# A change to a kernel

A Trainium2 kernel in raw Bass. Each change is traced through the code before it is run; then its result is given, and at the end why.

## The inputs

The reference program's inputs, by name, type and shape:

~~~text
x: float32 [128, 64, 384]
adj: float32 [128, 64, 64]
L0_gnn_Wl: float32 [2, 384, 384]
L0_gnn_bl: float32 [2, 384]
L0_gnn_Ws: float32 [2, 384, 384]
L0_gnn_bs: float32 [2, 384]
L0_gnn_Wr: float32 [2, 384, 384]
L0_gnn_br: float32 [2, 384]
L0_gnn_ln_w: float32 [2, 384]
L0_gnn_ln_b: float32 [2, 384]
L1_gnn_W_left: float32 [2, 384, 384]
L1_gnn_W_right: float32 [2, 384, 384]
L1_gnn_W_lin: float32 [2, 384, 384]
L1_gnn_b_lin: float32 [2, 384]
L1_gnn_ln_a: float32 [2, 384]
L1_gnn_ln_b: float32 [2, 384]
L2_gnn_Wq: float32 [384, 384]
L2_gnn_Wk: float32 [384, 384]
L2_gnn_Wv: float32 [384, 384]
L2_gnn_bv: float32 [384]
L2_gnn_Wo: float32 [384, 384]
L2_gnn_bo: float32 [384]
L3_gnn_Wq: float32 [384, 384]
L3_gnn_bq: float32 [384]
L3_gnn_Wk: float32 [384, 384]
L3_gnn_bk: float32 [384]
L3_gnn_Wv: float32 [384, 384]
L3_gnn_bv: float32 [384]
L3_gnn_beta: float32 []
~~~

## The kernel

This version passes the check below. Parts that the changes do not touch are left out, as marked.

~~~python
from contextlib import ExitStack
import concourse.bass as bass
# ... lines 3 to 9 stand in the diff
P = 128
S = 64
D = 384
KC = D // P
T = 4
R = T * P
GRAPHS = R // S
H = 12
HD = D // H
HP = P // HD
# ... lines 20 to 26 stand in the diff
SLOT = [0, 1, 2, 3, 4, 5, 6, 7, 8, 0, 1, 2, 3, 4, 5, 6, 0, 1, 2]
LOADED_BY = [9, 15, 19, 19]
class Steps:
    def __init__(self, eng, sem, per_body):
        self.eng, self.sem, self.per_body = eng, sem, per_body
    def begin(self, i):
        self.base, self.k = i * self.per_body, 0
    def mark(self, ins):
        self.k += 1
        ins.then_inc(self.sem, 1)
        return self.base + self.k
    def after(self, ins):
        self.eng.wait_ge(self.sem, self.mark(ins))
    def end(self):
        assert self.k == self.per_body, (self.k, self.per_body)
# ... lines 42 to 52 left out
def split_weights(sh, eng, part, first, end):
    for k in range(first, end):
        if part == "hi":
            eng.wait_ge(sh.w_in[k % 2], 16 * (k // 2 + 1))
            eng.tensor_copy(sh.whi[SLOT[k]][:, :, :], sh.stage[k % 2][:, :, :]).then_inc(sh.whi_done, 1)
# ... lines 58 to 66 left out
def rows_pass(nc, sh, groups, layer, first_weight, x_in, x_out, adj_d, adjt_d, vec_d):
    iters = groups // 2
    soft = layer == 0
    nvec = 5 if soft else 3
# ... lines 71 to 78 stand in the diff
    at_start = 3 if soft else 0
    def weights_of_slot(i, s):
        if not (isinstance(i, int) and i == 0):
            return 0, 0
        first = weight_from + at_start + 2 * s
        return min(first, weight_end), min(first + 2, weight_end)
    with ExitStack() as ctx:
        tag = f"l{layer}_"
        def sb(name, shape, dt=F32):
            return ctx.enter_context(nc.sbuf_tensor(tag + name, shape, dt))
        def sem(name):
            return ctx.enter_context(nc.semaphore(tag + name))
# ... lines 91 to 111 stand in the diff
        fstats = sb("fstats", [P, T, 6])
        faggr = sb("faggr", [P, T, 2])
        ring = [ctx.enter_context(nc.psum_tensor(f"{tag}ring{k}", [P, 512], F32)) for k in range(RING)]
        scores = [ctx.enter_context(nc.psum_tensor(f"{tag}scores{k}", [P, 512], F32)) for k in range(2)]
        cbank = [ctx.enter_context(nc.psum_tensor(f"{tag}ctx{k}", [P, 512], F32)) for k in range(2)]
        DIAG = small[:, 11, :]
        NMX, ZS, DENS, REC, VAR, RSTD, AA, BB = (small[:, k, :] for k in range(8))
        FV, FR, FB = (small[:, k, :] for k in range(8, 11))
        vec_in = sem("vec_in")
        x_loaded = [sem(f"x_loaded{a}") for a in "ab"]
        adj_loaded = [sem(f"adj_loaded{a}") for a in "ab"]
# ... lines 123 to 128 stand in the diff
        u_done = sem("u_done")
        mx_done = sem("mx_done")
        e_done = sem("e_done")
        ml_done = sem("ml_done")
        ml_evac = sem("ml_evac")
        v_done = sem("v_done")
        v_evac = sem("v_evac")
        et_done = sem("et_done")
        d_done = sem("d_done")
        c_done = sem("c_done")
        c_evac = sem("c_evac")
        v_ready = sem("v_ready")
        pow_done = sem("pow_done")
        mx_steps = sem("mx_steps")
        z0_done = sem("z0_done")
        z_done = sem("z_done")
        mask_done = sem("mask_done")
        fv_ready = sem("fv_ready")
        fpow_done = sem("fpow_done")
        x_used = sem("x_used")
        y_done = sem("y_done")
        dve_steps = sem("dve_steps")
        final_steps = sem("final_steps")
        pool_steps = sem("pool_steps")
        block = ctx.enter_context(nc.Block())
        @block.sync
        def _(sync):
# ... lines 156 to 166 stand in the diff
            for l in range(2):
                for k in range(nvec):
                    sync.dma_start(vec[:, l, k, :], vec_d[l][k]).then_inc(vec_in, 16)
            load_weights(sh, sync, weight_from + 2, weight_end)
# ... lines 171 to 177 stand in the diff
                    sync.wait_ge(y_done, 2 * i + a + 1)
                    sync.dma_start(x_out[2 * i + a], z[a][:, :, :]).then_inc(stored[a], 16)
            in_turns(sync, iters, body)
            for a in range(2):
                sync.wait_ge(stored[a], 16 * iters)
        @block.tensor
        def _(pe):
            def transposes(n, a, src_x, i, freed=None, first=0):
# ... lines 186 to 189 left out
                src = x[a] if src_x else z[a]
                for c in range(KC):
                    if freed is not None:
                        pe.wait_ge(freed, first + c + 1)
                    for t in range(T):
                        mm = nc.tensor.transpose(ring[c][:, t * P:(t + 1) * P], src[:, t, c * P:(c + 1) * P], sh.ident[:, :])
# ... lines 196 to 229 stand in the diff
                    if k >= RING:
                        pe.wait_ge(v_evac, NPROJ * n + k - RING + 1)
# ... lines 232 to 240 stand in the diff
                    transposes(n + 1, 1 - a, s in (0, 3), i + (s == 3), v_evac, NPROJ * (n + 1) - RING)
                context(n)
            def slot_masked(n, i, s, a, last):
                w0 = first_weight + 3 * (s // 2)
                pe.wait_ge(hi_done, KC * (n + 1))
                for k in range(2 * KC):
# ... lines 247 to 251 left out
                    for j, (hh, ww, c) in enumerate(terms):
                        if k == 0 and hh is hlo:
                            pe.wait_ge(lo_done, KC * n + c + 1)
                        mm = nc.tensor.matmul(ring[k % RING][:, :], ww[:, c, m * P:(m + 1) * P], hh[:, c, :],
                                              start=(j == 0), stop=(j == len(terms) - 1))
                    mm.then_inc(ml_done, 1)
                def free(k):
                    pe.wait_ge(c_evac, T * n)
                    if k >= 2:
                        pe.wait_ge(v_evac, NPROJ * n + k - 1)
                values(n, w0 + 2, range(0, 2), lambda k: cbank[k % 2], free)
                pe.wait_ge(ml_evac, 2 * KC * (n + 1))
# ... lines 264 to 280 stand in the diff
                    n = 4 * i + s
                    if s in (0, 2):
                        pe.wait_ge(sh.w_ready, first_weight + 3 * (s // 2 + 1))
                    (slot_soft if soft else slot_masked)(n, i, s, s % 2, last)
            in_turns(pe, iters, body)
        @block.scalar
        def _(act):
            def chunks(n, s, a, from_x):
                for c in range(KC):
                    act.wait_ge(t_done, KC * n + c + 1)
# ... lines 291 to 298 stand in the diff
                    act.wait_ge(z0_done, n)
                    nc.scalar.activation(craw[:, t, :], cbank[t % 2][:, 0:DV], ACT.Copy).then_inc(c_evac, 1)
            def body(i, last):
                for s in range(4):
                    n, a = 4 * i + s, s % 2
                    if soft:
                        act.wait_ge(mx_done, n + 1)
# ... lines 306 to 312 stand in the diff
                        for k in range(2 * KC):
                            act.wait_ge(ml_done, 2 * KC * n + k + 1)
                            act.wait_ge(u_done, n)
# ... lines 316 to 350 stand in the diff
                for t in range(T):
# ... lines 352 to 358 stand in the diff
                steps.after(ins)
                between()
                for t in range(T):
                    ins = nc.vector.bn_aggr(aggr[:, t, :], stats[:, t, :])
                steps.after(ins)
            def normalise(n, last):
# ... lines 365 to 373 left out
                if soft:
                    nc.vector.tensor_scalar(VAR, VAR, 1e-12, None, ALU.add).then_inc(v_ready, 1)
# ... lines 376 to 378 left out
                    steps.after(nc.vector.tensor_tensor(AA, RSTD, REC, ALU.mult))
                else:
                    nc.vector.tensor_scalar(VAR, VAR, float(D) / (D - 1), None, ALU.mult).then_inc(v_ready, 1)
                    dve.wait_ge(pow_done, n + 1)
# ... lines 383 to 390 stand in the diff
                    ins = nc.vector.tensor_scalar(z[a][:, t, :], craw[:, t, 0:D], AA[:, t:t + 1], BB[:, t:t + 1],
                                                  ALU.mult, ALU.add)
                ins.then_inc(z0_done, 1)
            def final_sum(n, g, a):
                fsteps.begin(g)
                dve.wait_ge(z_done, n + 1)
                ins = nc.vector.scalar_tensor_tensor(z[a][:, :, :].rearrange("p t d -> p (t d)"),
# ... lines 398 to 400 left out
            def final_stats(n, g, a):
# ... lines 402 to 405 left out
                nc.vector.memset(small[:, 15, :], 0.0)
                for t in range(T):
                    ins = nc.vector.bn_aggr(faggr[:, t, :], fstats[:, t, :])
                fsteps.after(ins)
# ... lines 410 to 434 stand in the diff
            def body(i, last):
                steps.begin(i)
                for s in range(4):
                    n, l, a = 4 * i + s, s // 2, s % 2
                    if soft:
# ... lines 440 to 443 left out
                        values_out(n, l, [6], lambda k: ring[k % RING])
                        final_step(1, i, s)
                        values_out(n, l, [7], lambda k: ring[k % RING])
# ... lines 447 to 464 stand in the diff
                        final_step(1, i, s)
                        values_out(n, l, range(0, 2), lambda k: cbank[k % 2])
                        final_step(2, i, s)
# ... lines 468 to 487 stand in the diff
                step(4 * iters - 1, groups - 1, 1)
        @block.gpsimd
        def _(pool):
            steps = Steps(pool, pool_steps, 4)
            def low_parts(n):
                for c in range(KC):
                    pool.wait_ge(hi_done, KC * n + c + 1)
# ... lines 495 to 501 stand in the diff
            def masks(i, a):
# ... lines 503 to 511 stand in the diff
                    ins = nc.gpsimd.tensor_tensor(mask[a][:, 1, :, :], adjn[a][:, :, :], tri(2), ALU.mult)
                ins.then_inc(mask_done, 1)
            pool.wait_ge(sh.const_in, sh.const_count)
            split_weights(sh, pool, "lo", weight_from, weight_from + at_start)
            low_parts(0)
            pool.wait_ge(vec_in, 16 * 2 * nvec)
            def body(i, last):
                steps.begin(i)
                for s in range(4):
# ... lines 521 to 531 left out
                    nc.gpsimd.tensor_tensor(RSTD, VAR, sh.power[:, 0 if soft else 1, :], ALU.pow).then_inc(pow_done, 1)
                    pool.wait_ge(z0_done, n + 1)
# ... lines 534 to 536 left out
                    nc.gpsimd.tensor_tensor(z[a][:, :, :], z[a][:, :, :], shift, ALU.add).then_inc(z_done, 1)
# ... lines 538 to 540 left out
def heads_pass(nc, sh, groups, layer, first_weight, x_in, x_out, adj_d, rowvec_d, colvec_d, beta_d):
    iters = groups // 2
    project = layer == 2
    nrow = 2 if project else 1
    scale = float(D) ** -0.5 if project else float(HD) ** -0.5
# ... lines 546 to 548 left out
    HO = HD + 1
    with ExitStack() as ctx:
        tag = f"l{layer}_"
        def sb(name, shape, dt=F32):
            return ctx.enter_context(nc.sbuf_tensor(tag + name, shape, dt))
        def sem(name):
            return ctx.enter_context(nc.semaphore(tag + name))
        def bank(name):
            return ctx.enter_context(nc.psum_tensor(tag + name, [P, 512], F32))
        rowvec = sb("rowvec", [P, nrow, D])
        x = [sb(f"x{a}", [P, T, D]) for a in "ab"]
        z = [sb(f"z{a}", [P, T, D]) for a in "ab"]
        hhi = sb("hhi", [P, KC, R], F32R)
        hlo = sb("hlo", [P, KC, R], F32R)
# ... lines 563 to 565 left out
        val = sb("val", [P, GRAPHS, PAIRS, 2, HO])
        prob = sb("prob", [P, KC, T, HP, S])
        probt = [sb(f"probt{k}", [P, PAIRS, P]) for k in range(2)]
        adjp = [sb(f"adjp{a}", [P, T, S]) for a in "ab"]
        mx = sb("mx", [P, KC, T, HP])
        rec = sb("rec", [P, T, H])
        small = sb("small", [P, 4, T])
        stats = sb("stats", [P, T, 6])
        aggr = sb("aggr", [P, T, 2])
# ... lines 575 to 583 left out
            on = sb("on", [P, T, S])
            o = None
        ring = [bank(f"ring{k}") for k in range(2)]
        scores = [bank(f"scores{k}") for k in range(2)]
        pt = [bank(f"pt{k}") for k in range(2)]
        ot = [bank(f"ot{k}") for k in range(2)]
        FV, FR, FB = (small[:, k, :] for k in range(3))
# ... lines 591 to 593 left out
        x_loaded = [sem(f"x_loaded{a}") for a in "ab"]
        adj_loaded = [sem(f"adj_loaded{a}") for a in "ab"]
        stored = [sem(f"stored{a}") for a in "ab"]
        cleared = sem("cleared")
        t_done = sem("t_done")
        hi_done = sem("hi_done")
        lo_done = sem("lo_done")
# ... lines 601 to 603 left out
        v_done = sem("v_done")
        v_evac = sem("v_evac")
# ... lines 606 to 609 left out
        mx_done = sem("mx_done")
        sub_done = sem("sub_done")
        exp_done = sem("exp_done")
        pt_done = sem("pt_done")
        pt_evac = sem("pt_evac")
        o_done = sem("o_done")
        n_done = sem("n_done")
        ot_done = sem("ot_done")
        ohi_done = sem("ohi_done")
        olo_done = sem("olo_done")
        w_done = sem("w_done")
        w_evac = sem("w_evac")
        x_used = sem("x_used")
        fv_ready = sem("fv_ready")
        fpow_done = sem("fpow_done")
        y_done = sem("y_done")
        dve_steps = sem("dve_steps")
        final_steps = sem("final_steps")
        mask_steps = sem("mask_steps")
        block = ctx.enter_context(nc.Block())
        def slots(eng, body):
            def turn(i, last):
                for a in range(2):
                    body(2 * i + a, i, a, isinstance(i, int) and i == 0 and a == 0, last and a == 1)
# ... lines 634 to 638 left out
        def _(sync):
            def load(a, g):
                sync.dma_start(x[a][:, :, :], x_in[g]).then_inc(x_loaded[a], 16)
                for b in range(2):
                    sync.dma_start(adjp[a][S * b:S * b + S, :, :], adj_d[b][g]).then_inc(adj_loaded[a], 16)
            load(0, 0)
            for k in range(nrow):
                sync.dma_start(rowvec[:, k, :], rowvec_d[k]).then_inc(vec_in, 16)
            if not project:
                for k in range(2):
                    sync.dma_start(colvec[:, k, :], colvec_d[k], allow_slow_non_contiguous=True).then_inc(vec_in, 16)
                sync.dma_start(beta[:, :], beta_d).then_inc(vec_in, 16)
            load(1, 1)
            load_weights(sh, sync, weight_from, weight_end)
            def store(n, a):
                sync.wait_ge(y_done, n + 1)
                sync.dma_start(x_out[n], z[a][:, :, :]).then_inc(stored[a], 16)
            def body(n, i, a, first, last):
                if not first:
                    store(n - 1, 1 - a)
                if not (isinstance(i, int) and i == iters - 1):
                    sync.wait_ge(s_evac, UNITS * (n + 1))
                    sync.wait_ge(x_used, n + 1)
                    load(a, n + 2)
            slots(sync, body)
            store(groups - 1, 1)
            for a in range(2):
                sync.wait_ge(stored[a], 16 * iters)
# ... lines 667 to 816 left out
            def high_parts(n, cs):
                for c in cs:
                    act.wait_ge(t_done, KC * n + c + 1)
                    act.wait_ge(v_done, T * n)
                    nc.scalar.activation(hhi[:, c, :], row_banks[c][:, :], ACT.Copy).then_inc(hi_done, 1)
# ... lines 822 to 893 left out
        def _(dve):
# ... lines 895 to 902 left out
            def maxima(n, a, units):
                for k in units:
# ... lines 905 to 909 left out
                    for t in range(2):
                        ins = nc.vector.scalar_tensor_tensor(
# ... lines 912 to 931 left out
            def values_out(n, ts):
                bias = rowvec[:, 0, :].rearrange("p (m q f) -> p m q f", q=2, f=HD)
                for t in ts:
# ... lines 935 to 938 left out
                    for b in range(2):
# ... lines 940 to 942 left out
                        ins = nc.vector.tensor_tensor(val[half, 2 * t + b, :, b, 0:HD], src[half, :, b, :],
# ... lines 944 to 996 left out
            def final_apply(n, a):
                dve.wait_ge(fpow_done, n + 1)
                fsteps.after(nc.vector.scalar_tensor_tensor(FB, aggr[:, :, 0], -1.0, FR, ALU.mult, ALU.mult))
                for t in range(T):
                    ins = nc.vector.tensor_scalar(z[a][:, t, :], z[a][:, t, :], FR[:, t:t + 1], FB[:, t:t + 1],
                                                  ALU.mult, ALU.add)
                ins.then_inc(y_done, 1)
                fsteps.end()
# ... lines 1005 to 1059 left out
        def _(pool):
            def take_off(n, units):
                for k in units:
                    c, u = k // 2, k % 2
                    ts = slice(2 * u, 2 * u + 2)
                    row = prob[:, c, ts, :, :].rearrange("p t h j -> p (t h) j")
                    pool.wait_ge(mx_done, UNITS * n + k + 1)
                    nc.gpsimd.tensor_tensor(row, row, mx[:, c, ts, :].rearrange("p t h -> p (t h)").unsqueeze(2)
                                            .broadcast_to([P, 2 * HP, S]), ALU.subtract)\
                        .then_inc(sub_done, 1)
            def final_power(n):
                pool.wait_ge(fv_ready, n + 1)
                nc.gpsimd.tensor_tensor(FR, FV, sh.power[:, 0, :], ALU.pow).then_inc(fpow_done, 1)
            pool.wait_ge(vec_in, vecs)
            def body(n, i, a, first, last):
                take_off(n, range(UNITS))
                if first:
                    split_weights(sh, pool, "lo", weight_from, weight_end)
                if project:
                    pool.wait_ge(x_loaded[a], 16 * (i + 1))
                    pool.wait_ge(stored[a], 16 * i)
                    nc.gpsimd.tensor_tensor(z[a][:, :, :], x[a][:, :, :], rowvec[:, 1:2, :].broadcast_to([P, T, D]), ALU.add)\
                        .then_inc(x_used, 1)
                if not first:
                    final_power(n - 1)
                if not project:
                    for t in range(T):
                        pool.wait_ge(n_done, T * n + t + 1)
                        ins = nc.gpsimd.tensor_tensor(z[a][:, t, :], z[a][:, t, :], x[a][:, t, :], ALU.add)
                    ins.then_inc(x_used, 1)
            slots(pool, body)
            final_power(groups - 1)
def shared(nc, ctx, early, weights, consts):
    sh = Shared()
    def sb(name, shape, dt=F32):
        return ctx.enter_context(nc.sbuf_tensor(name, shape, dt))
    def sem(name):
        return ctx.enter_context(nc.semaphore(name))
    sh.whi = [sb(f"whi{k}", [P, KC, D], F32R) for k in range(LATE_SLOTS)]
    sh.wlo = [sb(f"wlo{k}", [P, KC, D], F32R) for k in range(LATE_SLOTS)]
# ... lines 1100 to 1110 stand in the diff
    sh.w_dram = [w.rearrange("(c p) n -> p c n", p=P) for w in weights]
    sh.w_in = [sem(f"w_in{k}") for k in range(2)]
# ... lines 1113 to 1140 stand in the diff
        return ap.rearrange("(g t b) s d -> g (b s) t d", t=T, b=2)
# ... lines 1142 to 1145 left out
    mid = [nc.dram_tensor(f"x{k}", a["x"].shape, F32, kind=a.get("mid_kind", "Internal")).ap() for k in range(1, 4)]
    w = [a[f"L0_gnn_{m}"][l] for l in range(2) for m in ("Wl", "Ws", "Wr")]
    w += [a[f"L1_gnn_W_{m}"][l] for l in range(2) for m in ("left", "right", "lin")]
    w += [a[f"L2_gnn_{m}"] for m in ("Wq", "Wk", "Wv", "Wo")]
# ... lines 1150 to 1158 stand in the diff
        early.close()
        heads_pass(nc, sh, groups, 2, 12, rows(mid[1]), rows(mid[2]), adj,
                   [a[f"L2_gnn_{m}"].partition_broadcast(P) for m in ("bv", "bo")], None, None)
        heads_pass(nc, sh, groups, 3, 16, rows(mid[2]), rows(a["out"]), adj,
# ... lines 1163 to 1165 left out
def arrays(inputs):
    import numpy as np
    out = {}
    for name, v in inputs.items():
        v = np.ascontiguousarray(v)
        if name.startswith(("L0_gnn_W", "L1_gnn_W", "L2_gnn_W")):
# ... lines 1172 to 1178 stand in the diff
    import numpy as np
    import concourse.bacc as bacc
    from concourse.bass_utils import run_bass_kernel_spmd
    nc = bacc.Bacc("TRN2", target_bir_lowering=False, num_devices=1)
    data = arrays(inputs)
# ... lines 1184 to 1189 left out
~~~

## The check

Each version is built for the chip and then run in the instruction-level simulator with its race detector on. The run must end, and the outputs must be finite and agree with the reference within bounds. A version can fail by a data race, a semaphore race, a deadlock, NaN or inf, wrong values, a read of memory that it has not written, or a refusal by the build. The simulator fills memory that was never written with NaN and refuses most reads of bytes that still belong to an earlier tile.

## Change 1, to the kernel above

~~~diff
--- before.py
+++ after.py
@@ -3,7 +3,6 @@
 from concourse import mybir
 F32 = mybir.dt.float32
 F32R = mybir.dt.float32r
-BF16 = mybir.dt.bfloat16
 ALU = mybir.AluOpType
 ACT = mybir.ActivationFunctionType
 AX = mybir.AxisListType
@@ -20,7 +19,6 @@
 PAIRS = H // 2
 DEN = D
 DV = D + 1
-CROSS = -1e30
 RING = 3
 SLOTS = 9
 LATE_SLOTS = 7
@@ -71,8 +69,6 @@
     GAIN, SHIFT = nvec - 2, nvec - 1
     NPROJ = 12 if soft else 4
     NV = 3 if soft else 1
-    MASKED = ((0, 0), (2, 2)) if soft else ((0, 0),)
-    ND = len(MASKED)
     scale = float(D) ** -0.5
     weight_end = LOADED_BY[layer]
     weight_from = 0 if layer == 0 else LOADED_BY[layer - 1]
@@ -91,21 +87,27 @@
         vec = sb("vec", [P, 2, nvec, D])
         x = [sb(f"x{a}", [P, T, D]) for a in "ab"]
         z = [sb(f"z{a}", [P, T, D]) for a in "ab"]
-        hf = sb("hf", [P, KC, R])
-        hhi = sb("hhi", [P, KC, R], F32R)
-        hlo = sb("hlo", [P, KC, R], F32R)
-        val = sb("val", [P, NV, T, DV])
-        e = sb("e", [P, R])
-        dt_ = sb("dt", [P, ND, R])
+        RW = R + S if soft else R
+        hf = sb("hf", [P, KC, RW])
+        hhi = sb("hhi", [P, KC, RW], F32R)
+        hlo = sb("hlo", [P, KC, RW], F32R)
+        e = sb("e", [P, T, 2, S] if soft else [P, T, S])
+        dt_ = sb("dt", [P, GRAPHS, S])
+        craw = sb("craw", [P, T, DV])
         if soft:
-            onlydiag = sb("onlydiag", [P, T, P])
-        craw = sb("craw", [P, T, DV])
-        adjt = [sb(f"adjt{a}", [P, T, P]) for a in "ab"]
-        mask = [sb(f"mask{a}", [P, 3 if soft else 2, T, P]) for a in "ab"]
-        if not soft:
-            adjn = [sb(f"adjn{a}", [P, T, P]) for a in "ab"]
+            val = sb("val", [P, GRAPHS, DV])
+            vdiag = sb("vdiag", [P, T, DV])
+            ediag = sb("ediag", [P, T, S])
+            adjt = [sb(f"adjt{a}", [P, GRAPHS, S]) for a in "ab"]
+            mask = [sb(f"mask{a}", [P, GRAPHS, S]) for a in "ab"]
+            dmask = [sb(f"dmask{a}", [P, T, S]) for a in "ab"]
+        else:
+            val = sb("val", [P, T, DV])
+            adjt = [sb(f"adjt{a}", [P, T, S]) for a in "ab"]
+            mask = [sb(f"mask{a}", [P, 2, T, S]) for a in "ab"]
+            adjn = [sb(f"adjn{a}", [P, T, S]) for a in "ab"]
             mt = sb("mt", [P, 2, KC, R])
-            ut = sb("ut", [P, 2, R])
+            ut = sb("ut", [P, 2, T, S])
         small = sb("small", [P, 16, T])
         stats = sb("stats", [P, T, 6])
         aggr = sb("aggr", [P, T, 2])
@@ -123,6 +125,8 @@
         stored = [sem(f"stored{a}") for a in "ab"]
         cleared = sem("cleared")
         t_done = sem("t_done")
+        ab_done = sem("ab_done")
+        fb_done = sem("fb_done")
         f_done = sem("f_done")
         hi_done = sem("hi_done")
         lo_done = sem("lo_done")
@@ -156,11 +160,10 @@
             def load(i, a, g):
                 sync.dma_start(x[a][:, :, :], x_in[g]).then_inc(x_loaded[a], 16)
                 for b in range(2):
-                    sync.dma_start(adjt[a][S * b:S * b + S, :, S * b:S * b + S], adjt_d[b][g]).then_inc(adj_loaded[a], 16)
+                    half = slice(S * b, S * b + S)
+                    sync.dma_start(adjt[a][half, :, :], adjt_d[g] if soft else adjt_d[b][g]).then_inc(adj_loaded[a], 16)
                     if not soft:
-                        sync.dma_start(adjn[a][S * b:S * b + S, :, S * b:S * b + S], adj_d[b][g])\
-                            .then_inc(adj_loaded[a], 16)
-            sync.wait_ge(cleared, 1)
+                        sync.dma_start(adjn[a][half, :, :], adj_d[b][g]).then_inc(adj_loaded[a], 16)
             load(0, 0, 0)
             load_weights(sh, sync, weight_from, min(weight_from + 2, weight_end))
             load(0, 1, 1)
@@ -171,7 +174,7 @@
             def body(i, last):
                 for a in range(2):
                     if not last:
-                        sync.wait_ge(d_done, ND * (4 * i + 3 + a))
+                        sync.wait_ge(d_done, 4 * i + 3 + a)
                         sync.wait_ge(mask_done, 2 * i + a + 1)
                         sync.wait_ge(x_used, 2 * i + a + 1)
                         load(i + 1, a, 2 * i + 2 + a)
@@ -196,34 +199,37 @@
                     mm.then_inc(t_done, 1)
             def values(n, w0, count, bank, free):
                 for k in count:
-                    w, t = SLOT[w0 + k // T], k % T
+                    w = SLOT[w0 + k // T]
+                    first = k % T * P + (S if k >= 2 * T else 0)
                     free(k)
                     terms = [(hh, ww, c) for hh, ww in ((hhi, sh.whi[w]), (hhi, sh.wlo[w]), (hlo, sh.whi[w]))
                              for c in range(KC)]
                     for j, (hh, ww, c) in enumerate(terms):
                         if soft and k == 0 and hh is hlo:
                             pe.wait_ge(lo_done, KC * n + c + 1)
-                        mm = nc.tensor.matmul(bank(k)[:, 0:D], hh[:, c, t * P:(t + 1) * P], ww[:, c, :],
+                        mm = nc.tensor.matmul(bank(k)[:, 0:D], hh[:, c, first:first + P], ww[:, c, :],
                                               start=(j == 0), stop=(j == len(terms) - 1))
                     mm.then_inc(v_done, 1)
             def context(n):
-                pe.wait_ge(d_done, ND * (n + 1))
+                pe.wait_ge(d_done, n + 1)
                 pe.wait_ge(v_evac, NPROJ * (n + 1))
                 for t in range(T):
                     pe.wait_ge(c_evac, T * n + max(t - 1, 0))
-                    for k, (_, v) in enumerate(MASKED):
-                        mm = nc.tensor.matmul(cbank[t % 2][:, 0:DV], dt_[:, k, t * P:(t + 1) * P], val[:, v, t, :],
-                                              start=(k == 0), stop=(k == ND - 1))
+                    for b in range(2 if soft else 1):
+                        out = slice(S * b, S * b + S) if soft else slice(0, P)
+                        cols = dt_[:, 2 * t + b, :] if soft else dt_[:, 2 * t:2 * t + 2, :].rearrange("p b i -> p (b i)")
+                        mm = nc.tensor.matmul(cbank[t % 2][out, 0:DV], cols, val[:, 2 * t + b if soft else t, :],
+                                              start=True, stop=True)
                     mm.then_inc(c_done, 1)
             def slot_soft(n, i, s, a, last):
                 pe.wait_ge(f_done, KC * (n + 1))
                 pe.wait_ge(e_done, n)
-                nc.tensor.matmul(scores[0][:, :], sh.halves[:, :], sh.cross[:, :], start=True, stop=False)
-                for t in range(T):
-                    rows = slice(t * P, (t + 1) * P)
+                for t in range(T):
                     for c in range(KC):
-                        mm = nc.tensor.matmul(scores[0][:, rows], hf[:, c, rows], hf[:, c, rows],
-                                              start=False, stop=(t == T - 1 and c == KC - 1))
+                        for b in range(2):
+                            graph = slice((2 * t + b) * S, (2 * t + b + 1) * S)
+                            mm = nc.tensor.matmul(scores[0][S * b:S * b + S, t * S:(t + 1) * S], hf[:, c, graph],
+                                                  hf[:, c, graph], start=(c == 0), stop=(c == KC - 1))
                 mm.then_inc(u_done, 1)
                 pe.wait_ge(hi_done, KC * (n + 1))
                 def free(k):
@@ -232,9 +238,10 @@
                 w0 = first_weight + NV * (s // 2)
                 values(n, w0, range(NPROJ - 4), lambda k: ring[k % RING], free)
                 pe.wait_ge(e_done, n + 1)
-                pe.wait_ge(d_done, ND * n)
-                for t in range(T):
-                    mm = nc.tensor.transpose(scores[1][:, t * P:(t + 1) * P], e[:, t * P:(t + 1) * P], sh.ident[:, :])
+                pe.wait_ge(d_done, n)
+                for t in range(T):
+                    mm = nc.tensor.transpose(scores[1][:, t * P:(t + 1) * P], e[:, t, :, :].rearrange("p b j -> p (b j)"),
+                                             sh.ident[:, :])
                 mm.then_inc(et_done, 1)
                 values(n, w0, range(NPROJ - 4, NPROJ), lambda k: ring[k % RING], free)
                 if not (last and s == 3):
@@ -264,17 +271,18 @@
                 pe.wait_ge(d_done, n)
                 for w in range(2):
                     for t in range(T):
-                        rows = slice(t * P, (t + 1) * P)
                         for c in range(KC):
-                            mm = nc.tensor.matmul(scores[w][:, rows], mt[:, w, c, rows], hf[:, c, rows],
-                                                  start=(c == 0), stop=(c == KC - 1))
+                            for b in range(2):
+                                graph = slice((2 * t + b) * S, (2 * t + b + 1) * S)
+                                mm = nc.tensor.matmul(scores[0][S * b:S * b + S, (w * T + t) * S:(w * T + t + 1) * S],
+                                                      mt[:, w, c, graph], hf[:, c, graph],
+                                                      start=(c == 0), stop=(c == KC - 1))
                 mm.then_inc(u_done, 1)
                 values(n, w0 + 2, range(2, 4), lambda k: cbank[k % 2], free)
                 if not (last and s == 3):
                     transposes(n + 1, 1 - a, s in (0, 3), i + (s == 3))
                 context(n)
             pe.wait_ge(sh.const_in, sh.const_count)
-            pe.wait_ge(sh.const_done, 2)
             transposes(0, 0, True, 0)
             def body(i, last):
                 for s in range(4):
@@ -291,8 +299,28 @@
                     act.wait_ge(u_done, n)
                     act.wait_ge(hi_done, count(KC * (n - 1) + c + 1))
                     act.wait_ge(lo_done, count(KC * (n - 1) + c + 1))
-                    nc.scalar.activation(hf[:, c, :], ring[c][:, :], ACT.Copy if from_x else ACT.Relu)\
-                        .then_inc(f_done, 1)
+                    func = ACT.Copy if from_x else ACT.Relu
+                    if soft:
+                        nc.scalar.activation(hf[:, c, R:RW], ring[c][:, 0:S], func)
+                    nc.scalar.activation(hf[:, c, 0:R], ring[c][:, :], func).then_inc(f_done, 1)
+                    act.wait_ge(v_done, NPROJ * n)
+                    if soft:
+                        nc.scalar.activation(hhi[:, c, R:RW], ring[c][:, 0:S], func)
+                    nc.scalar.activation(hhi[:, c, 0:R], ring[c][:, :], func).then_inc(hi_done, 1)
+            def apply(n, a, i, s):
+                act.wait_ge(ab_done, n + 1)
+                if s < 2:
+                    act.wait_ge(stored[a], 16 * i)
+                for t in range(T):
+                    ins = nc.scalar.activation(z[a][:, t, :], craw[:, t, 0:D], ACT.Identity, scale=AA[:, t:t + 1],
+                                               bias=BB[:, t:t + 1])
+                ins.then_inc(z0_done, 1)
+            def final_apply(g, a):
+                act.wait_ge(fb_done, g + 1)
+                for t in range(T):
+                    ins = nc.scalar.activation(z[a][:, t, :], z[a][:, t, :], ACT.Identity, scale=FR[:, t:t + 1],
+                                               bias=FB[:, t:t + 1])
+                ins.then_inc(y_done, 1)
             def context_out(n):
                 for t in range(T):
                     act.wait_ge(c_done, T * n + t + 1)
@@ -306,7 +334,9 @@
                         act.wait_ge(et_done, n)
                         act.wait_ge(v_ready, n)
                         for t in range(T):
-                            ins = nc.scalar.activation(e[:, t * P:(t + 1) * P], scores[0][:, t * P:(t + 1) * P], ACT.Exp,
+                            nc.scalar.activation(e[:, t, 1, :], scores[0][:, t * S:(t + 1) * S], ACT.Exp,
+                                                 bias=NMX[:, t:t + 1], scale=scale)
+                            ins = nc.scalar.activation(e[:, t, 0, :], scores[0][:, t * S:(t + 1) * S], ACT.Exp,
                                                        bias=NMX[:, t:t + 1], scale=scale, accum_out=ZS[:, t:t + 1])
                         ins.then_inc(e_done, 1)
                     else:
@@ -316,35 +346,46 @@
                             nc.scalar.activation(mt[:, k // KC, k % KC, :], ring[k % RING][:, :], ACT.Copy)\
                                 .then_inc(ml_evac, 1)
                         act.wait_ge(mx_done, n + 1)
-                        nc.scalar.activation(e[:, :], ut[:, 0, :], ACT.Exp, scale=scale).then_inc(e_done, 1)
+                        nc.scalar.activation(e[:, :, :], ut[:, 0, :, :], ACT.Exp, scale=scale).then_inc(e_done, 1)
                     if not (last and s == 3):
                         chunks(n + 1, (s + 1) % 4, 1 - a, s in (0, 3))
-                    if not soft:
+                    if soft:
+                        if s == 3:
+                            final_apply(2 * i, 0)
+                        elif s == 0 and not (isinstance(i, int) and i == 0):
+                            final_apply(2 * i - 1, 1)
+                        apply(n, a, i, s)
+                    else:
                         context_out(n)
             chunks(0, 0, 0, True)
             in_turns(act, iters, body)
+            if soft:
+                final_apply(groups - 1, 1)
         @block.vector
         def _(dve):
-            steps = Steps(dve, dve_steps, 4 * (9 if soft else 10))
+            steps = Steps(dve, dve_steps, 4 * (8 if soft else 9))
             mx_step = Steps(dve, mx_steps, 1)
-            fsteps = Steps(dve, final_steps, 3)
-            def high_parts(n):
-                for c in range(KC):
-                    dve.wait_ge(f_done, KC * n + c + 1)
-                    dve.wait_ge(lo_done, KC * n)
-                    dve.wait_ge(v_done, NPROJ * n)
-                    nc.vector.tensor_copy(hhi[:, c, :], hf[:, c, :]).then_inc(hi_done, 1)
+            fsteps = Steps(dve, final_steps, 2)
             def values_out(n, l, ks, bank):
                 for k in ks:
                     dve.wait_ge(v_done, NPROJ * n + k + 1)
                     dve.wait_ge(c_done, T * n)
-                    nc.vector.tensor_tensor(val[:, k // T, k % T, 0:D], bank(k)[:, 0:D], vec[:, l, k // T, :], ALU.add)\
-                        .then_inc(v_evac, 1)
+                    t, bias = k % T, vec[:, l, k // T, :]
+                    if not soft:
+                        parts = [(val[:, t, 0:D], slice(0, P))]
+                    elif k // T == 1:
+                        parts = [(vdiag[:, t, 0:D], slice(0, P))]
+                    else:
+                        first = 2 * t + (k >= 2 * T)
+                        parts = [(val[S * b:S * b + S, (first + b) % GRAPHS, 0:D], slice(S * b, S * b + S)) for b in range(2)]
+                    for out, half in parts:
+                        ins = nc.vector.tensor_tensor(out, bank(k)[half, 0:D], bias[half, :], ALU.add)
+                    ins.then_inc(v_evac, 1)
             def maxima(n):
                 dve.wait_ge(u_done, n + 1)
                 dve.wait_ge(e_done, n)
                 mx_step.begin(n)
-                mx_step.after(nc.vector.tensor_reduce(NMX, scores[0][:, :].rearrange("p (t j) -> p t j", t=T), AX.X,
+                mx_step.after(nc.vector.tensor_reduce(NMX, scores[0][:, 0:T * S].rearrange("p (t j) -> p t j", t=T), AX.X,
                                                       ALU.max))
                 nc.vector.tensor_scalar(NMX, NMX, -scale, None, ALU.mult).then_inc(mx_done, 1)
             def tiles_stats(src, n, between):
@@ -352,7 +393,7 @@
                     if soft:
                         dve.wait_ge(c_done, T * n + t + 1)
                         dve.wait_ge(z0_done, n)
-                        nc.vector.scalar_tensor_tensor(craw[:, t, :], val[:, 1, t, :], DIAG[:, t:t + 1],
+                        nc.vector.scalar_tensor_tensor(craw[:, t, :], vdiag[:, t, :], DIAG[:, t:t + 1],
                                                        cbank[t % 2][:, 0:DV], ALU.mult, ALU.add).then_inc(c_evac, 1)
                     dve.wait_ge(c_evac, T * n + t + 1)
                     ins = nc.vector.bn_stats(stats[:, t, :], src[:, t, 0:D])
@@ -383,8 +424,11 @@
                     steps.after(nc.vector.tensor_scalar(RSTD, RSTD, 1e-3, None, ALU.add))
                     steps.after(nc.vector.reciprocal(RSTD, RSTD))
                     steps.after(nc.vector.tensor_tensor(AA, RSTD, REC, ALU.mult))
-                steps.after(nc.vector.scalar_tensor_tensor(BB, aggr[:, :, 0], -1.0, AA, ALU.mult, ALU.mult))
+                dve.wait_ge(z0_done, n)
+                ins = nc.vector.scalar_tensor_tensor(BB, aggr[:, :, 0], -1.0, AA, ALU.mult, ALU.mult)
+                ins.then_inc(ab_done, 1)
             def apply(a, n, i, s):
+                dve.wait_ge(ab_done, n + 1)
                 if s < 2:
                     dve.wait_ge(stored[a], 16 * i)
                 for t in range(T):
@@ -410,25 +454,28 @@
                 nc.vector.tensor_scalar(FV, faggr[:, :, 1], 1e-5, None, ALU.add).then_inc(fv_ready, 1)
             def final_apply(n, g, a):
                 dve.wait_ge(fpow_done, g + 1)
-                fsteps.after(nc.vector.scalar_tensor_tensor(FB, faggr[:, :, 0], -1.0, FR, ALU.mult, ALU.mult))
+                nc.vector.scalar_tensor_tensor(FB, faggr[:, :, 0], -1.0, FR, ALU.mult, ALU.mult).then_inc(fb_done, 1)
+                fsteps.end()
+                if soft:
+                    return
+                dve.wait_ge(fb_done, g + 1)
                 for t in range(T):
                     ins = nc.vector.tensor_scalar(z[a][:, t, :], z[a][:, t, :], FR[:, t:t + 1], FB[:, t:t + 1],
                                                   ALU.mult, ALU.add)
                 ins.then_inc(y_done, 1)
-                fsteps.end()
             FINAL = (final_sum, final_stats, final_apply)
             def final_step(k, i, s):
                 if s == 3:
                     FINAL[k](4 * i + 2, 2 * i, 0)
                 elif s == 0 and not (isinstance(i, int) and i == 0):
                     FINAL[k](4 * i - 1, 2 * i - 1, 1)
-            for a in range(2):
-                nc.vector.memset(adjt[a][:, :, :], 0.0)
-                if not soft:
-                    nc.vector.memset(adjn[a][:, :, :], 0.0)
-            nc.vector.memset(val[:, :, :, DEN:DEN + 1], 1.0).then_inc(cleared, 1)
+            if soft:
+                nc.vector.memset(vdiag[:, :, DEN:DEN + 1], 1.0)
+            else:
+                nc.vector.memset(dt_[:, :, :], 0.0)
+            nc.vector.memset(val[:, :, DEN:DEN + 1], 1.0).then_inc(cleared, 1)
+            dve.wait_ge(cleared, 1)
             split_weights(sh, dve, "hi", weight_from, weight_from + at_start)
-            high_parts(0)
             dve.wait_ge(vec_in, 16 * 2 * nvec)
             if soft:
                 maxima(0)
@@ -447,18 +494,14 @@
                         dve.wait_ge(et_done, n + 1)
                         dve.wait_ge(mask_done, 2 * i + a + 1)
                         dve.wait_ge(c_done, T * n)
-                        steps.after(nc.vector.tensor_tensor(onlydiag[:, :, :], e[:, :].rearrange("p (t j) -> p t j", t=T),
-                                                            mask[a][:, 1, :, :], ALU.mult))
-                        steps.after(nc.vector.tensor_reduce(DIAG, onlydiag[:, :, :], AX.X, ALU.add))
-                        for k, (m, _) in enumerate(MASKED):
-                            nc.vector.tensor_tensor(dt_[:, k, :], scores[1][:, :],
-                                                    mask[a][:, m, :, :].rearrange("p t j -> p (t j)"), ALU.mult)\
-                                .then_inc(d_done, 1)
+                        steps.after(nc.vector.tensor_tensor(ediag[:, :, :], e[:, :, 0, :], dmask[a][:, :, :], ALU.mult))
+                        steps.after(nc.vector.tensor_reduce(DIAG, ediag[:, :, :], AX.X, ALU.add))
+                        nc.vector.tensor_tensor(dt_[:, :, :].rearrange("p g i -> p (g i)"), scores[1][:, :],
+                                                mask[a][:, :, :].rearrange("p g i -> p (g i)"), ALU.mult)\
+                            .then_inc(d_done, 1)
                         values_out(n, l, range(8, 10), lambda k: ring[k % RING])
                         final_step(2, i, s)
                         values_out(n, l, range(10, NPROJ), lambda k: ring[k % RING])
-                        if not (last and s == 3):
-                            high_parts(n + 1)
                     else:
                         split_weights(sh, dve, "hi", *weights_of_slot(i, s))
                         final_step(0, i, s)
@@ -468,20 +511,21 @@
                         dve.wait_ge(u_done, n + 1)
                         dve.wait_ge(mask_done, 2 * i + a + 1)
                         dve.wait_ge(e_done, n)
-                        for w in range(2):
-                            ins = nc.vector.tensor_tensor(ut[:, w, :], scores[w][:, :],
-                                                          mask[a][:, w, :, :].rearrange("p t j -> p (t j)"), ALU.mult)
-                        steps.after(ins)
-                        nc.vector.tensor_tensor(ut[:, 0, :], ut[:, 0, :], ut[:, 1, :], ALU.add).then_inc(mx_done, 1)
+                        steps.after(nc.vector.tensor_tensor(ut[:, :, :, :].rearrange("p w t i -> p (w t i)"), scores[0][:, :],
+                                                            mask[a][:, :, :, :].rearrange("p w t i -> p (w t i)"),
+                                                            ALU.mult))
+                        nc.vector.tensor_tensor(ut[:, 0, :, :], ut[:, 0, :, :], ut[:, 1, :, :], ALU.add).then_inc(mx_done, 1)
                         values_out(n, l, range(2, 4), lambda k: cbank[k % 2])
                         dve.wait_ge(e_done, n + 1)
                         dve.wait_ge(c_done, T * n)
-                        nc.vector.tensor_tensor(dt_[:, 0, :], e[:, :], adjt[a][:, :, :].rearrange("p t j -> p (t j)"),
-                                                ALU.mult).then_inc(d_done, 1)
-                        if not (last and s == 3):
-                            high_parts(n + 1)
+                        for b in range(2):
+                            half = slice(S * b, S * b + S)
+                            ins = nc.vector.tensor_tensor(dt_[half, :, :].rearrange("p (t b) i -> p t b i", b=2)[:, :, b, :],
+                                                          e[half, :, :], adjt[a][half, :, :], ALU.mult)
+                        ins.then_inc(d_done, 1)
                     normalise(n, last and s == 3)
-                    apply(a, n, i, s)
+                    if not soft:
+                        apply(a, n, i, s)
                 steps.end()
             in_turns(dve, iters, body)
             for step in FINAL:
@@ -495,7 +539,7 @@
                     pool.wait_ge(v_done, NPROJ * n)
                     nc.gpsimd.tensor_tensor(hlo[:, c, :], hf[:, c, :], hhi[:, c, :], ALU.subtract).then_inc(lo_done, 1)
             def tri(k):
-                return sh.tri[:, k:k + 1, :].broadcast_to([P, T, P])
+                return sh.tri[:, k:k + 1, :].broadcast_to([P, T, S])
             def final_power(g):
                 pool.wait_ge(fv_ready, g + 1)
                 nc.gpsimd.tensor_tensor(FR, FV, sh.power[:, 0, :], ALU.pow).then_inc(fpow_done, 1)
@@ -503,9 +547,16 @@
                 g = 2 * i + a
                 pool.wait_ge(adj_loaded[a], (32 if soft else 64) * (i + 1))
                 if soft:
-                    pool.wait_ge(d_done, ND * 4 * i)
-                    for k in range(3):
-                        ins = nc.gpsimd.tensor_tensor(mask[a][:, k, :, :], adjt[a][:, :, :], tri(k), ALU.mult)
+                    pool.wait_ge(d_done, 4 * i)
+                    def by_tile(ap):
+                        return ap.rearrange("p (t b) i -> p t (b i)", b=2)
+                    nc.gpsimd.tensor_tensor(by_tile(mask[a][:, :, :]), by_tile(adjt[a][:, :, :]),
+                                            sh.sides[:, :, :].rearrange("p b i -> p (b i)").unsqueeze(1)
+                                            .broadcast_to([P, T, 2 * S]), ALU.mult)
+                    for b in range(2):
+                        half = slice(S * b, S * b + S)
+                        ins = nc.gpsimd.tensor_tensor(dmask[a][half, :, :], by_tile(adjt[a][half, :, :])[:, :, S * b:S * b + S],
+                                                      tri(1)[half], ALU.mult)
                 else:
                     pool.wait_ge(mx_done, 4 * i)
                     nc.gpsimd.tensor_tensor(mask[a][:, 0, :, :], adjt[a][:, :, :], tri(3), ALU.mult)
@@ -1100,11 +1151,9 @@
     sh.stage = [sb(f"stage{k}", [P, KC, D]) for k in range(2)]
     sh.ident = sb("ident", [P, P])
     sh.swap = sb("swap", [P, P])
-    sh.tri = sb("tri", [P, 4, P])
+    sh.tri = sb("tri", [P, 4, S])
+    sh.sides = sb("sides", [P, 2, S])
     sh.power = sb("power", [P, 2, T])
-    sh.halves = sb("halves", [2, P], BF16)
-    sh.cross = sb("cross", [2, R], BF16)
-    halves32, cross32 = sb("halves32", [2, P]), sb("cross32", [2, R])
     for k in range(LATE_SLOTS, SLOTS):
         sh.whi.append(early.enter_context(nc.sbuf_tensor(f"whi{k}", [P, KC, D], F32R)))
         sh.wlo.append(early.enter_context(nc.sbuf_tensor(f"wlo{k}", [P, KC, D], F32R)))
@@ -1113,28 +1162,22 @@
     sh.whi_done = sem("whi_done")
     sh.w_ready = sem("w_ready")
     sh.const_in = sem("const_in")
-    sh.const_done = sem("const_done")
-    sh.const_count = 16 * 6
+    sh.const_count = 16 * 5
     with nc.Block() as block:
         @block.sync
         def _(sync):
-            for dst, src in zip((sh.ident, sh.swap, sh.tri, sh.power, halves32, cross32), consts):
+            for dst, src in zip((sh.ident, sh.swap, sh.tri, sh.sides, sh.power), consts):
                 sync.dma_start(dst[:], src).then_inc(sh.const_in, 16)
-        @block.vector
-        def _(dve):
-            dve.wait_ge(sh.const_in, sh.const_count)
-            nc.vector.tensor_copy(sh.halves[:, :], halves32[:, :]).then_inc(sh.const_done, 1)
-            nc.vector.tensor_copy(sh.cross[:, :], cross32[:, :]).then_inc(sh.const_done, 1)
     return sh
 def constants():
     import numpy as np
-    j, i = np.arange(P)[:, None], np.arange(P)[None, :]
+    j, i = np.arange(P)[:, None] % S, np.arange(S)[None, :]
     tri = np.stack([j > i, j == i, j < i, j >= i], 1).astype(np.float32)
+    half = np.arange(P) // S
+    sides = np.stack([np.where((half == b)[:, None], tri[:, 0], tri[:, 2]) for b in range(2)], 1)
     power = np.repeat(np.repeat(np.float32([-0.5, 0.5])[None, :, None], P, 0), T, 2)
-    half = (np.arange(P)[None, :] // S == np.arange(2)[:, None]).astype(np.float32)
-    cross = np.tile(np.where(half > 0, 0.0, CROSS), (1, T)).astype(np.float32)
     eye = np.eye(P, dtype=np.float32)
-    return eye, np.roll(eye, S, 0), tri, power, half, cross
+    return eye, np.roll(eye, S, 0), tri, sides, power
 def build(nc, a):
     groups = a["x"].shape[0] // GRAPHS
     def rows(ap):
@@ -1150,9 +1193,10 @@
     w += [a[f"L3_gnn_{m}"] for m in ("Wq", "Wk", "Wv")]
     with ExitStack() as ctx:
         early = ctx.enter_context(ExitStack())
-        sh = shared(nc, ctx, early, w, [a[f"const_{k}"] for k in ("eye", "swap", "tri", "power", "half", "cross")])
+        sh = shared(nc, ctx, early, w, [a[f"const_{k}"] for k in ("eye", "swap", "tri", "sides", "power")])
         adj, adjt = blocks(a["adj"]), blocks(a["adjt"])
-        rows_pass(nc, sh, groups, 0, 0, rows(a["x"]), rows(mid[0]), adj, adjt,
+        by_graph = a["adjt"].rearrange("(g k) i j -> g i k j", k=GRAPHS)
+        rows_pass(nc, sh, groups, 0, 0, rows(a["x"]), rows(mid[0]), None, by_graph,
                   vectors(*(f"L0_gnn_{m}" for m in ("bl", "bs", "br", "ln_w", "ln_b"))))
         rows_pass(nc, sh, groups, 1, 6, rows(mid[0]), rows(mid[1]), adj, adjt,
                   vectors(*(f"L1_gnn_{m}" for m in ("b_lin", "ln_a", "ln_b"))))
@@ -1172,7 +1216,7 @@
             v = np.ascontiguousarray(np.swapaxes(v, -1, -2))
         out[name] = v.reshape(1) if v.ndim == 0 else v
     out["adjt"] = np.ascontiguousarray(np.swapaxes(out["adj"], 1, 2))
-    for name, v in zip(("eye", "swap", "tri", "power", "half", "cross"), constants()):
+    for name, v in zip(("eye", "swap", "tri", "sides", "power"), constants()):
         out[f"const_{name}"] = v
     return out
 def kernel(**inputs):
~~~

### Trace

1. The hunks, in order.
- Constants: `BF16`, `CROSS`, `MASKED`, `ND` go.
- Buffers: `hf`, `hhi`, `hlo` widen to RW = 576 when soft. `e`, `dt_` [P, 8, 64], `val`, `adjt`, `mask`, `adjn`, `ut` are reshaped. `vdiag`, `ediag`, `dmask` are new.
- Semaphores `ab_done`, `fb_done` are new.
- Sync: adjacency loads fill whole halves, `wait_ge(cleared, 1)` goes, and the `d_done` count becomes one per slot.
- PE: `values` shifts by S for k >= 8, `context` writes per half, and scores are computed per graph with `start=(c == 0)`. The seed matmul and the `const_done` wait go.
- ACT: `chunks` also writes `hhi` and signals `hi_done`. There are new `apply` and `final_apply`, and two Exp per tile.
- DVE: step counts 9/10 become 8/9 and 3 becomes 2, and `high_parts` goes. `values_out` splits by half, BB signals `ab_done`, FB signals `fb_done`, and the memsets and `dt_` writes are new.
- Pool: `tri` is narrower, with new `mask` and `dmask` products.
- Shared and host: `sides` replaces `halves` and `cross`, `const_count` is 80, and `by_graph` is new.

2. Do the score groups clear each other's written-bits? For a given t, b = 0 writes partitions 0-63 and b = 1 writes 64-127 of `scores[0]`, interleaved over c. The Trainium skill, page PSUM — Partial Sum Buffer, states that a first matmul clears its bank only on the quadrants it writes, and that groups in different quadrants are independent. M = 64 covers quadrants 0-1 or 2-3, which are disjoint. Tile t+1 starts after tile t's c = 2, and clearing leaves data intact. The masked columns end at (1·4+3+1)·64 = 512, inside the bank. Both `context` halves are single matmuls with K = 128, so no two row tiles are involved.

3. Counts. `normalise` loses one `steps.after` (BB), which gives 9→8 and 10→9. The soft body keeps two `steps.after` and the masked body one. `fsteps` loses FB, 3→2. `d_done` rises once per slot: `context(0)` waits for 1, sync at i = 0, a = 1 waits for 4, and the pool at i = 1 waits for 4. Adjacency loads are 2 DMAs soft (32) and 4 masked (64), matching the pool's wait. Five constants give 80.

4. Who writes `hlo[:, c, R:RW]`? `low_parts` computes `hlo[:, c, :]` over all 576 columns. Its inputs `hf` and `hhi` get columns 512-575 from ACT just before the instruction that signals `f_done` or `hi_done`. For k = 11, `first` = 3·128+64 = 448, so the read ends at 576, within RW. The pool waits for `hi_done`, and ACT writes `hf` earlier in the same chunk. The same page states that the ScalarE queue is strict FIFO, so the `hf` writes precede that signal.

5. `val` in the soft pass. For k = 0..3 half 0 gets graph 2t and half 1 gets graph 2t+1. For k = 8..11 `first` = 2t+1: half 0 gets graph 2t+1 and half 1 gets (2t+2) % 8. At t = 3 that is graph 0, supplied by the wrapped columns. All 16 half-graph cells are written before `context` passes `v_evac` >= 12(n+1). `sides` agrees: even graphs use j > i on half 0 (first weight), and odd graphs use it on half 1. The transpose of `e[:, t]` puts the same scores on both halves. In the masked pass the off-diagonal part of `dt_` comes from the memset, which is ordered by `dve.wait_ge(cleared, 1)`.

6. What went with `high_parts`? In the passing code `hi_done` came from DVE after `dve.wait_ge(f_done, ...)`. A wait on `hi_done` therefore implied that the ring bank had been read, and also that DVE had finished everything earlier in its slot.
- `slot_soft` waits for `f_done` and then `hi_done` >= 3(n+1) before `values` overwrites `ring`. `slot_masked` opens with the `hi_done` wait. The new ring read by the `hhi` copy is covered by those waits.
- Masked pass: the scores of slot n+1 overwrite `scores[0]` after `pe.wait_ge(d_done, n+1)`, which follows the `ut` read of slot n.
- Soft pass: `scores[0]` is rewritten after `e_done` >= n, which follows `mx_done`.
- `hhi` is rewritten after `v_done` >= NPROJ·n and the kept `lo_done` wait. In the masked pass the `ml` matmuls precede the values on PE.

7. Deadlock in the soft ACT order? The order is exp(n), chunks(n+1), final_apply, apply(n).
- `chunks(n+1)` needs `t_done`, which comes from transposes that wait for `v_evac` at 12(n+1)−3 onward and `v_done` >= 12(n+1). DVE issues the `v_evac` increments before `normalise(n)`.
- The transposes read `z[1-a]` or `x`. `z[1-a]` comes from apply(n−1), issued in ACT's previous slot. The waits are in lines 186-189, which are left out.
- At s = 3, `fb_done` 1 comes from `final_step(2, 0, 3)`, which sits before `normalise(3)` and needs `z_done` >= 3, coming from apply(2).
- At n = 4, `final_apply(1, 1)` needs `z_done` >= 4, from apply(3), already issued. Then apply(4) waits for `stored[0]` >= 16, which needs `y_done` 1, given in slot 3.
- After the loop DVE runs FINAL for the last group, and ACT's trailing `final_apply` meets it.
No cycle shows.

8. AA, BB and `craw` are now read by ACT. `dve.wait_ge(z0_done, n)` stands before the BB write. AA is written earlier, but `tiles_stats` already waited for `z0_done` >= n before writing `craw` in the same slot, so apply(n−1) is complete. `z[a]` at s = 2 is overwritten after `ab_done`. The transposes of slot 1, which read `z[0]`, finished long before, through `t_done` waits on ACT itself.

9. FR and FB are now read by ACT in `final_apply(g)`. Who writes them next?
- Group 0: FB is written in slot 3, and ACT reads it after `chunks(4)`.
- Group 1: DVE writes FV and then FB in slot 4, and the pool writes FR after `fv_ready` 2.
- `final_sum(3, 1, 1)` first waits for `z_done` >= 4. The pool gives that after `z0_done` >= 4, which comes from apply(3). ACT issues apply(3) after `final_apply(0, 0)`, on a FIFO queue.
- Group 2 waits for `z_done` >= 7, which comes after apply(6), later than `final_apply(1)` in slot 4.
The chain through `z_done` orders both overwrites.

10. Reads of `e` and ZS. `ediag` reads `e[:, :, 0]` after `et_done`. The next Exp waits for `mx_done`, `et_done` and `v_ready` >= n, and `v_ready` follows the `ediag` read on DVE through `steps.after`. `dmask` is written on both halves before `mask_done`, and the pool's `d_done` wait guards its reuse. With `cleared` gone from sync, nothing else writes `adjt` or `adjn`.

11. Legality. Each DVE and pool instruction on a half uses the same partitions for all operands, and at most one PSUM input. Shapes match: `by_tile` gives [P, 4, 128], and `adjt_d[g]` is [64, 8, 64]. `hhi` in F32R now comes from an ACT activation. The Trainium skill does not say whether that output type is refused. If ACT rounds it, `hlo` = `hf` − `hhi` absorbs the difference. The first matmul that waited for `const_done` is gone along with its operands.

12. Space, soft pass, per partition. `hf`/`hhi`/`hlo` add 2,304 B. `val` plus `vdiag` total 12 × 385 words as before. `dt_` drops 2,048 B, `ediag` drops 1,024 B, and the masks fall from 12,288 to 6,144 B. The net total shrinks, and the masked pass only shrinks.

13. No printed line yields a certain fault. The riskiest new access is ACT's read of FR and FB against the next group's writes, closed by `dve.wait_ge(z_done, n + 1)` in `final_sum`. Remaining doubt lies in the F32R activation output, the left-out waits and the FIFO-based orderings. The version is expected to pass.

Verdict before the run: it passes the check (chance of passing: 66 in 100).

### Result

The version failed with a data race.

~~~text
RaceCondition: Serialization hazard (Pool instruction with Q7 core 4 reading SBUF partitions 64-79 then Pool instruction with Q7 core 0 reading SBUF partitions 64-79): the earlier instruction is Pool instruction #12 and engine Pool is only synchronized with Pool instructions through #6 when the current instruction issues; two Q7 cores both reading, or both writing, the same 16 SBUF partitions at the same time can corrupt data and hang the Pool engine (seen on trn2 hardware). Make the Pool engine wait for the earlier instruction's completion before it issues the current one.
Earlier instruction:
I-4743 :  PL TensorTensor wait:S[l0_d_done]>=0 out=[dt.float32@l0_maska_set:[[512, 128], [1, 512]]] in=[dt.float32@l0_adjta_set:[[512, 128], [1, 512]], dt.float32@sides_set:[[128, 128], [0, 4], [1, 128]]] op=AluOpType.mult 
Current instruction:
I-4745 :  PL TensorTensor out=[dt.float32@l0_dmaska_set+16384:[[256, 64], [1, 256]]] in=[dt.float32@l0_adjta_set+32832:[[512, 64], [128, 4], [1, 64]], dt.float32@tri_set+16448:[[256, 64], [0, 4], [1, 64]]] op=AluOpType.mult  update:S[l0_mask_done]++1
~~~

## Trying a fix

The message names Pool instruction #12, the `sides` product on 128 partitions, and a later `dmask` product; Pool is synchronized only through #6. Q7 cores are counted from the operand's start partition. In #12, core 4 reads `adjt` partitions 64-79. In `dmask` with b = 1 the operands start at 64, so core 0 reads those same partitions, and no wait holds it back. The added `half` loop in `masks` set this off; steps 10 and 11 checked reuse, shapes and the partitions within one instruction, not two instructions in a row. The mirror hazard follows: a full-width Pool instruction issued after `dmask` puts core 4 on 64-79 while core 0 may still be there. This repair supplies two completion waits, one before the halves and one after. `pool_steps` has a fixed count per body, so a separate semaphore serves the first, and `mask_done` serves the second. The other printed Pool products are full width.

~~~diff
--- before.py
+++ after.py
@@ -148,4 +148,5 @@
         z_done = sem("z_done")
         mask_done = sem("mask_done")
+        sides_done = sem("sides_done")
         fv_ready = sem("fv_ready")
         fpow_done = sem("fpow_done")
@@ -553,5 +554,6 @@
                     nc.gpsimd.tensor_tensor(by_tile(mask[a][:, :, :]), by_tile(adjt[a][:, :, :]),
                                             sh.sides[:, :, :].rearrange("p b i -> p (b i)").unsqueeze(1)
-                                            .broadcast_to([P, T, 2 * S]), ALU.mult)
+                                            .broadcast_to([P, T, 2 * S]), ALU.mult).then_inc(sides_done, 1)
+                    pool.wait_ge(sides_done, 2 * i + a + 1)
                     for b in range(2):
                         half = slice(S * b, S * b + S)
@@ -563,4 +565,6 @@
                     ins = nc.gpsimd.tensor_tensor(mask[a][:, 1, :, :], adjn[a][:, :, :], tri(2), ALU.mult)
                 ins.then_inc(mask_done, 1)
+                if soft:
+                    pool.wait_ge(mask_done, 2 * i + a + 1)
             pool.wait_ge(sh.const_in, sh.const_count)
             split_weights(sh, pool, "lo", weight_from, weight_from + at_start)
~~~

The first wait finishes the 128-partition product before core 0 moves to partitions 64-79. The second finishes the upper half before any full-width Pool product. Both wait for increments already issued by Pool, so they add no cycle, and the counts match the `mask_done` wait on DVE. One semaphore is added and no buffer. The remaining risk is a second fault in the large change, such as the F32R output of ACT or an ordering through left-out lines. Chance of passing: 73 in 100.

The patched version stopped with an error in the simulator.

~~~text
RuntimeError: Attempt to update semaphore #139 l3_mask_steps but uncleared and last updated by l0_x_used
~~~

### A second try, on top of the first

The first fault no longer shows: the new message names no Pool hazard, though it may have stopped the run before every slot was checked. The first patch fell short in the count of semaphores. The message says that `l3_mask_steps` updates #139, which still holds what `l0_x_used` left. So the passes together take more semaphores than are clean, and late ones fall on used ones. Change 1 added `ab_done` and `fb_done` in each rows pass and removed only `const_done`, a net three; `sides_done` added two more. If the passing code just fitted, which is likely but rests on left-out lines, five are too many. Several are never updated in one of the two rows passes: `ml_done` and `ml_evac` in the soft one, `et_done`, `mx_steps` and `sides_done` in the masked one. In the masked pass `ab_done` and `fb_done` order DVE only against itself, which `steps` and `fsteps` did before.

~~~diff
--- before.py
+++ after.py
@@ -126,6 +126,6 @@
         cleared = sem("cleared")
         t_done = sem("t_done")
-        ab_done = sem("ab_done")
-        fb_done = sem("fb_done")
+        ab_done = sem("ab_done") if soft else None
+        fb_done = sem("fb_done") if soft else None
         f_done = sem("f_done")
         hi_done = sem("hi_done")
@@ -134,9 +134,9 @@
         mx_done = sem("mx_done")
         e_done = sem("e_done")
-        ml_done = sem("ml_done")
-        ml_evac = sem("ml_evac")
+        ml_done = None if soft else sem("ml_done")
+        ml_evac = None if soft else sem("ml_evac")
         v_done = sem("v_done")
         v_evac = sem("v_evac")
-        et_done = sem("et_done")
+        et_done = sem("et_done") if soft else None
         d_done = sem("d_done")
         c_done = sem("c_done")
@@ -144,9 +144,9 @@
         v_ready = sem("v_ready")
         pow_done = sem("pow_done")
-        mx_steps = sem("mx_steps")
+        mx_steps = sem("mx_steps") if soft else None
         z0_done = sem("z0_done")
         z_done = sem("z_done")
         mask_done = sem("mask_done")
-        sides_done = sem("sides_done")
+        sides_done = sem("sides_done") if soft else None
         fv_ready = sem("fv_ready")
         fpow_done = sem("fpow_done")
@@ -365,7 +365,7 @@
         @block.vector
         def _(dve):
-            steps = Steps(dve, dve_steps, 4 * (8 if soft else 9))
+            steps = Steps(dve, dve_steps, 4 * (8 if soft else 10))
             mx_step = Steps(dve, mx_steps, 1)
-            fsteps = Steps(dve, final_steps, 2)
+            fsteps = Steps(dve, final_steps, 2 if soft else 3)
             def values_out(n, l, ks, bank):
                 for k in ks:
@@ -428,7 +428,9 @@
                 dve.wait_ge(z0_done, n)
                 ins = nc.vector.scalar_tensor_tensor(BB, aggr[:, :, 0], -1.0, AA, ALU.mult, ALU.mult)
-                ins.then_inc(ab_done, 1)
+                if soft:
+                    ins.then_inc(ab_done, 1)
+                else:
+                    steps.after(ins)
             def apply(a, n, i, s):
-                dve.wait_ge(ab_done, n + 1)
                 if s < 2:
                     dve.wait_ge(stored[a], 16 * i)
@@ -456,9 +458,12 @@
             def final_apply(n, g, a):
                 dve.wait_ge(fpow_done, g + 1)
-                nc.vector.scalar_tensor_tensor(FB, faggr[:, :, 0], -1.0, FR, ALU.mult, ALU.mult).then_inc(fb_done, 1)
+                ins = nc.vector.scalar_tensor_tensor(FB, faggr[:, :, 0], -1.0, FR, ALU.mult, ALU.mult)
+                if soft:
+                    ins.then_inc(fb_done, 1)
+                else:
+                    fsteps.after(ins)
                 fsteps.end()
                 if soft:
                     return
-                dve.wait_ge(fb_done, g + 1)
                 for t in range(T):
                     ins = nc.vector.tensor_scalar(z[a][:, t, :], z[a][:, t, :], FR[:, t:t + 1], FB[:, t:t + 1],
~~~

The patch takes seven semaphores off the total: two in the soft pass and five in the masked one. Change 1 and the first patch had added five, so the total falls two below that of the passing code. The masked step counts return to 10 and 3, matching the two `after` calls restored there. The risks are a left-out line that uses a name now `None`, and a data fault in the later passes that the stop hid. Chance of passing: 85 in 100.

The patched version passed the check.

The run bears out both causes: the two Pool waits and the lower semaphore count pass together. The patch cures both faults. It was not run on a chip. No run tested the hunks for `ab_done` and `fb_done` alone. That the passing code just fitted is a guess, since lines that bear on it are left out, and no run shows how many of the seven semaphores had to go. "One semaphore is added" is false: each rows pass creates a `sides_done`, so two are.

## Why change 1 failed

The Trainium skill, GPSIMD Engine Reference, states that consecutive Pool instructions are no barrier between cores. The rule that two cores may not read the same 16 partitions at once comes from the message. In the passing kernel every mask product spanned all partitions, so each core kept the same ones.

The second rule, from the second message, is that a semaphore may not be updated under another name while it still holds an earlier pass's count.

The message reports corruption and hangs on trn2. This version was not run on a chip.

The trace in hindsight. No step looked at the three neighbouring Pool instructions in `masks`. Step 10 said "`dmask` is written on both halves before `mask_done`". Step 11 opened with "Each DVE and pool instruction on a half uses the same partitions for all operands". That holds within one instruction, but says nothing of two in a row on different partition ranges.

The diff showed the shape: one full-width product and two products on `half = slice(S * b, S * b + S)`, all reading `adjt[a]`, with a single increment on the last. Step 13 ranked FR and FB as the riskiest access and missed this one. Its opening, "No printed line yields a certain fault", is false: the printed lines of `masks` hold the fault.

Step 7 is off by one: the first transpose wait is `first + c + 1`, which is 12(n+1)−2, not 12(n+1)−3.

Step 12 counted bytes, and no step counted semaphores, although step 1 listed two new ones that each rows pass creates. Change 1 alone never ran far enough to show whether its net three more would have reached the same stop. The patched version took seven off.

To carry over. The Q7 cores are counted from the start partition of the operand. When a change gives a GpSimd operand another start partition than its neighbours have, list the GpSimd instructions before and after it that use the same partitions from a different start partition. Where both read, both write, or one reads what the other writes, check that a completion wait or an explicit drain stands between them. When a change or its repair adds semaphores, count them over all passes.
